# Macaron layer: quantized LoRA feed-forward, sixteen-head attention, feed-forward again

A Trainium2 kernel in Tile, and a series of changes to it. Each change is traced through the code, then its result is given.

The kernel keeps all eight batches of `x` in SBUF and runs a feed-forward stack, sixteen-head attention and the same feed-forward stack on each. After the loads and memsets, every step is a task with a time given to `at`; `run_tasks` emits the tasks sorted by time, 32 time units to a turn, and each turn handles two pairs of heads while feed-forward blocks of other batches fill the gaps. The PE writes PSUM tiles of the tags `scores` (two slots) and `g0`, `g1`, `acc0`, `acc1` (one slot each); VectorE, ScalarE and Pool do the norms, softmax and Gelu, and `exchange` finishes the transpose of the attention weights with DMAs. Semaphores and slot waits are derived from the order in which the tasks touch the tiles. The closing loop over `before` also chains the instructions of each engine in that order, so the scheduler cannot swap two of them.

## The reference

~~~python
import numpy as np
import jax
import jax.numpy as jnp
def _softmax(x, axis=-1):
    return jax.nn.softmax(x, axis=axis)
def _gelu(x):
    return jax.nn.gelu(x, approximate=True)
def _silu(x):
    return jax.nn.silu(x)
def _sigmoid(x):
    return jax.nn.sigmoid(x)
def _layernorm(x, axis=-1, eps=1e-05):
    m = jnp.mean(x, axis=axis, keepdims=True)
    v = jnp.var(x, axis=axis, keepdims=True)
    return (x - m) / jnp.sqrt(v + eps)
def _scatter_add(tgt, idx, src, axis=0):
    return tgt.at[idx].add(src)
def _segment_sum(src, seg, n):
    return jax.ops.segment_sum(src, seg, n)
kernel_name = 'mk_macaron_d1_jaxref_r8_1e36f4'
def setup_inputs(seed: int=0):
    np.random.seed(seed)
    _w = jnp.asarray
    def _L0_attn_setup():
        import jax, jax.numpy as jnp
        import numpy as np
        from math import sqrt
        DIM, RANK, NHEADS = (128, 64, 16)
        B, T = (2, 256)
        key = jax.random.key(seed)
        kx, kq, kk, kv = jax.random.split(key, 4)
        QK_a = sqrt(6.0 / (RANK + DIM))
        VO_a = sqrt(6.0 / (NHEADS * DIM + DIM))
        x = jax.random.normal(kx, (B, T, DIM), dtype=jnp.float32)
        Q = jax.random.uniform(kq, (NHEADS, RANK, DIM), jnp.float32, -QK_a, QK_a)
        K = jax.random.uniform(kk, (NHEADS, RANK, DIM), jnp.float32, -QK_a, QK_a)
        VO = jax.random.uniform(kv, (NHEADS, DIM, DIM), jnp.float32, -VO_a, VO_a)
        return {'x': x, 'Q': Q, 'K': K, 'VO': VO}
    _L0_attn_in = _L0_attn_setup()
    def _L0_ffn_setup():
        import jax, jax.numpy as jnp
        import numpy as np
        GROUP = 16
        EPS = 1e-05
        def _dequant(q, scale):
            w = q.astype(jnp.float32) / 7.5 - 1.0
            return w * jnp.repeat(scale, GROUP, axis=1)
        def _qlora_linear(x, q, scale, bias, la, lb):
            w = _dequant(q, scale)
            base = jnp.einsum('btd,od->bto', x, w) + bias
            lora = jnp.einsum('btr,or->bto', jnp.einsum('btd,rd->btr', x, la), lb)
            return base + lora
        def _layernorm(x, g, b):
            mu = jnp.mean(x, axis=-1, keepdims=True)
            var = jnp.mean(jnp.square(x - mu), axis=-1, keepdims=True)
            return (x - mu) * jax.lax.rsqrt(var + EPS) * g + b
        key = jax.random.key(seed)
        ks = jax.random.split(key, 6)
        D, R, B, T = (128, 32, 8, 512)
        x = jax.random.normal(ks[0], (B, T, D), dtype=jnp.float32)
        qweights = jax.random.randint(ks[1], (6, D, D), 0, 16, dtype=jnp.int32)
        scales = jax.random.uniform(ks[2], (6, D, D // GROUP), dtype=jnp.float32)
        biases = jax.random.normal(ks[3], (6, D), dtype=jnp.float32) * 0.02
        lora_a = jax.random.normal(ks[4], (6, R, D), dtype=jnp.float32) * 0.02
        lora_b = jax.random.normal(ks[5], (6, D, R), dtype=jnp.float32) * 0.02
        ln_gamma = jnp.ones((3, D), dtype=jnp.float32)
        ln_beta = jnp.zeros((3, D), dtype=jnp.float32)
        return {'x': x, 'qweights': qweights, 'scales': scales, 'biases': biases, 'lora_a': lora_a, 'lora_b': lora_b, 'ln_gamma': ln_gamma, 'ln_beta': ln_beta}
    _L0_ffn_in = _L0_ffn_setup()
    _d = {'L0_attn_x': _L0_attn_in['x'], 'L0_attn_Q': _L0_attn_in['Q'], 'L0_attn_K': _L0_attn_in['K'], 'L0_attn_VO': _L0_attn_in['VO'], 'L0_ffn_qweights': _L0_ffn_in['qweights'], 'L0_ffn_scales': _L0_ffn_in['scales'], 'L0_ffn_biases': _L0_ffn_in['biases'], 'L0_ffn_lora_a': _L0_ffn_in['lora_a'], 'L0_ffn_lora_b': _L0_ffn_in['lora_b'], 'L0_ffn_ln_gamma': _L0_ffn_in['ln_gamma'], 'L0_ffn_ln_beta': _L0_ffn_in['ln_beta']}
    _x0 = _d['L0_attn_x']
    _d['L0_attn_x'] = jax.random.normal(jax.random.fold_in(jax.random.key(seed), 1), (8, 512, 128), dtype=_x0.dtype)
    del _x0
    return _d
def reference(L0_attn_x, L0_attn_Q, L0_attn_K, L0_attn_VO, L0_ffn_qweights, L0_ffn_scales, L0_ffn_biases, L0_ffn_lora_a, L0_ffn_lora_b, L0_ffn_ln_gamma, L0_ffn_ln_beta):
    def _L0_attn_ref(x, Q, K, VO):
        import jax, jax.numpy as jnp
        import numpy as np
        from math import sqrt
        DIM, RANK, NHEADS = (128, 64, 16)
        B, T = (2, 256)
        dim = x.shape[-1]
        xq = jnp.einsum('btd,hrd->bthr', x, Q)
        xk = jnp.einsum('bud,hrd->buhr', x, K)
        scores = jnp.einsum('bthr,buhr->bthu', xq, xk) / sqrt(dim)
        attn = jax.nn.softmax(scores, axis=3)
        return jnp.einsum('bthu,bud,hde->bte', attn, x, VO)
    def _L0_ffn_ref(x, qweights, scales, biases, lora_a, lora_b, ln_gamma, ln_beta):
        import jax, jax.numpy as jnp
        import numpy as np
        GROUP = 16
        EPS = 1e-05
        def _dequant(q, scale):
            w = q.astype(jnp.float32) / 7.5 - 1.0
            return w * jnp.repeat(scale, GROUP, axis=1)
        def _qlora_linear(x, q, scale, bias, la, lb):
            w = _dequant(q, scale)
            base = jnp.einsum('btd,od->bto', x, w) + bias
            lora = jnp.einsum('btr,or->bto', jnp.einsum('btd,rd->btr', x, la), lb)
            return base + lora
        def _layernorm(x, g, b):
            mu = jnp.mean(x, axis=-1, keepdims=True)
            var = jnp.mean(jnp.square(x - mu), axis=-1, keepdims=True)
            return (x - mu) * jax.lax.rsqrt(var + EPS) * g + b
        h = x
        for blk in range(3):
            i0, i1 = (2 * blk, 2 * blk + 1)
            y = _qlora_linear(h, qweights[i0], scales[i0], biases[i0], lora_a[i0], lora_b[i0])
            y = _layernorm(y, ln_gamma[blk], ln_beta[blk])
            y = jax.nn.gelu(y, approximate=False)
            y = _qlora_linear(y, qweights[i1], scales[i1], biases[i1], lora_a[i1], lora_b[i1])
            h = y + h
        return h
    x = L0_attn_x
    x = x + 0.5 * _L0_ffn_ref(_layernorm(x, axis=-1), L0_ffn_qweights, L0_ffn_scales, L0_ffn_biases, L0_ffn_lora_a, L0_ffn_lora_b, L0_ffn_ln_gamma, L0_ffn_ln_beta)
    x = x + _L0_attn_ref(_layernorm(x, axis=-1), L0_attn_Q, L0_attn_K, L0_attn_VO)
    x = x + 0.5 * _L0_ffn_ref(_layernorm(x, axis=-1), L0_ffn_qweights, L0_ffn_scales, L0_ffn_biases, L0_ffn_lora_a, L0_ffn_lora_b, L0_ffn_ln_gamma, L0_ffn_ln_beta)
    return x
_drawn_inputs = setup_inputs
def setup_inputs(seed=0):
    import zlib
    import numpy as np
    out = dict(_drawn_inputs(seed))
    spreads = {'L0_ffn_ln_gamma': (1.0, 0.2), 'L0_ffn_ln_beta': (0.0, 0.1)}
    factors = {'L0_ffn_biases': 4.573, 'L0_ffn_lora_a': 5.124, 'L0_ffn_lora_b': 5.261}
    for name, (base, spread) in spreads.items():
        noise = np.random.default_rng([zlib.crc32(name.encode()), seed]).standard_normal(out[name].shape)
        drawn = base * np.exp(spread * noise) if base else spread * noise
        out[name] = jnp.asarray(drawn.astype(out[name].dtype))
    for name, factor in factors.items():
        out[name] = (out[name] * factor).astype(out[name].dtype)
    return out
~~~

## The kernel

This version passes the check below.

~~~python
import math
from contextlib import ExitStack
import concourse.bass as bass
import concourse.tile as tile
from concourse import mybir
from concourse.bass import ts
from concourse.masks import make_identity
from concourse._compat import with_exitstack
F32 = mybir.dt.float32
I32 = mybir.dt.int32
AF = mybir.ActivationFunctionType
ALU = mybir.AluOpType
AX = mybir.AxisListType
@with_exitstack
def kernel_body(
    ctx: ExitStack,
    tc: tile.TileContext,
    x: bass.AP,
    wq: bass.AP,
    wk: bass.AP,
    vo: bass.AP,
    qweights: bass.AP,
    scales: bass.AP,
    biases: bass.AP,
    lora_a: bass.AP,
    lora_b: bass.AP,
    ln_gamma: bass.AP,
    ln_beta: bass.AP,
    out: bass.AP,
):
    nc = tc.nc
    B, T, D = x.shape
    H, R, _ = wq.shape
    NL = qweights.shape[0]
    NB = NL // 2
    NG = scales.shape[2]
    GROUP = D // NG
    LR = lora_a.shape[1]
    P = 128
    NC = T // P
    Q4 = P // 32
    EPS = 1e-5
    HP = H // 2
    SUP = 32.0
    assert 2 * R == P and H % 2 == 0
    assert D == P and T == NC * P == 512
    const = ctx.enter_context(tc.tile_pool(name="const", bufs=1))
    work = ctx.enter_context(tc.tile_pool(name="work", bufs=3))
    small = ctx.enter_context(tc.tile_pool(name="small", bufs=8))
    psum = ctx.enter_context(tc.tile_pool(name="psum", bufs=1, space=bass.MemoryType.PSUM))
    def bank(name, tag):
        return psum.tile([P, NC, P], F32, tag=tag, name=name, bufs=1)
    ident = const.tile([P, P], F32, name="ident")
    make_identity(nc, ident)
    mhalf = const.tile([P, NC], F32, name="mhalf")
    nc.gpsimd.memset(mhalf, -0.5)
    vecs = const.tile([P, D], F32, name="vecs")
    nc.gpsimd.memset(vecs, 0.0)
    dummy = const.tile([P, 4], F32, name="dummy")
    nc.gpsimd.memset(dummy, 0.0)
    xs = [const.tile([P, NC, D], F32, name=f"x{b}") for b in range(B)]
    def load_x(b):
        nc.sync.dma_start(out=xs[b], in_=x[b].rearrange("(p c) d -> p c d", c=NC))
    q_i = const.tile([P, NL, D], I32, name="q_i")
    qk_sb = work.tile([P, 2, HP, D], F32, tag="eT", name="qk_sb", bufs=2)
    q_sb, k_sb = qk_sb[:, 0, :, :], qk_sb[:, 1, :, :]
    sc = const.tile([P, NL, NG], F32, name="sc")
    la = const.tile([LR, NL, D], F32, name="la")
    lb = const.tile([P, NL, LR], F32, name="lb")
    bias_bc = const.tile([P, NB, D], F32, name="bias_bc")
    vo_sb = const.tile([P, H, D], F32, name="vo_sb")
    groups = [(0, 2), (2, NL)]
    def load_q(l0, l1):
        nc.scalar.dma_start(
            out=q_i[:, l0:l1, :], in_=qweights.rearrange("l o d -> o l d")[:, l0:l1, :]
        )
    load_x(0)
    nc.scalar.dma_start(out=sc, in_=scales.rearrange("l o g -> o l g"))
    load_q(*groups[0])
    nc.sync.dma_start(out=lb, in_=lora_b.rearrange("l o r -> o l r"))
    nc.sync.dma_start(out=la, in_=lora_a.rearrange("l r d -> r l d"))
    load_q(*groups[1])
    nc.sync.dma_start(out=vecs[0:NL, :], in_=biases)
    nc.sync.dma_start(out=vecs[NL : NL + NB, :], in_=ln_gamma)
    nc.sync.dma_start(out=vecs[NL + NB : NL + 2 * NB, :], in_=ln_beta)
    nc.sync.dma_start(out=q_sb, in_=wq.rearrange("(g two) r d -> (two r) g d", two=2))
    nc.sync.dma_start(out=k_sb, in_=wk.rearrange("(g two) r d -> (two r) g d", two=2))
    nc.scalar.dma_start(
        out=bias_bc,
        in_=biases.rearrange("(k two) d -> two k d", two=2)[0].partition_broadcast(P),
    )
    load_x(1)
    load_x(2)
    nc.sync.dma_start(out=vo_sb, in_=vo.rearrange("h d e -> d h e"))
    for b in range(3, B):
        load_x(b)
    tasks = []
    def at(t, fn, *args):
        tasks.append((t, len(tasks), fn, args))
    def run_tasks():
        for _, _, fn, args in sorted(tasks, key=lambda x: x[:2]):
            fn(*args)
        tasks.clear()
    block = nc.cur_bb.bb.instructions
    begin = len(block)
    def table(fn):
        nc.scalar.activation(dummy[:, 0:1], dummy[:, 1:2], fn)
    warm = {}
    def busy(n):
        for _ in range(n):
            nc.tensor.transpose(warm["p"], ident, ident)
    def idle_bank(tag):
        if tag == "scores":
            p = psum.tile([P, 2, T], F32, tag=tag, name=f"warm_{tag}", bufs=2)
            warm["p"] = p[:, 0, :P]
        else:
            warm["p"] = bank(f"warm_{tag}", tag)[:, 0, :]
    cols = const.tile([P, NL + 2 * NB], F32, name="cols")
    ncol = NL + 2 * NB
    beta_at = NL + NB
    def columns():
        pt = bank("pt_cols", "g1")
        nc.tensor.transpose(pt[:, 0, :ncol], vecs[:ncol, :], ident[:ncol, :ncol])
        nc.scalar.copy(cols, pt[:, 0, :ncol])
    w = const.tile([P, NL, NG, GROUP], F32, name="w")
    wf = w.rearrange("p l g k -> p l (g k)")
    lbT = const.tile([LR, NL, P], F32, name="lbT")
    wT = const.tile([P, NL, P], F32, name="wT")
    class Weights:
        def __init__(self, l0, l1):
            self.l0, self.l1, self.n = l0, l1, l1 - l0
        def dequantized(self):
            l = slice(self.l0, self.l1)
            nc.vector.tensor_scalar(wf[:, l, :], q_i[:, l, :], 1.0 / 7.5, -1.0, ALU.mult, ALU.add)
            nc.vector.tensor_tensor(
                w[:, l], w[:, l],
                sc[:, l, :].unsqueeze(3).to_broadcast([P, self.n, NG, GROUP]), ALU.mult,
            )
        def lora_turn(self):
            self.pt = pt = bank(f"pt_lb{self.l0}", "acc1")
            for l in range(self.n):
                nc.tensor.transpose(pt[:LR, l, :], lb[:, self.l0 + l, :], ident)
        def lora_keep(self):
            nc.vector.tensor_copy(lbT[:, self.l0 : self.l1, :], self.pt[:LR, : self.n, :])
        def lora(self):
            self.pl = bank(f"pl{self.l0}", "acc1")
            for l in range(self.n):
                nc.tensor.matmul(
                    self.pl[:, l, :], lhsT=lbT[:, self.l0 + l, :], rhs=la[:, self.l0 + l, :],
                    start=True, stop=True,
                )
        def add(self):
            l = slice(self.l0, self.l1)
            nc.vector.tensor_tensor(wf[:, l, :], wf[:, l, :], self.pl[:, : self.n, :], ALU.add)
        def turn(self):
            pt = bank(f"pt_w{self.l0}", "acc1")
            for l in range(self.n):
                nc.tensor.transpose(pt[:, l, :], wf[:, self.l0 + l, :], ident)
            nc.scalar.copy(wT[:, self.l0 : self.l1, :], pt[:, : self.n, :])
    qT_w = const.tile([P, HP, P], F32, name="qT_w")
    kT_w = const.tile([P, HP, P], F32, name="kT_w")
    def projection_weights(src, dst, g0, scale, nm, t, t_keep):
        def turn():
            pt = bank(f"pt_{nm}{g0}", "acc1")
            for j in range(NC):
                nc.tensor.transpose(pt[:, j, :], src[:, g0 + j, :], ident)
            at_keep.append(pt)
        at_keep = []
        at(t, turn)
        at(t_keep, lambda: nc.scalar.mul(dst[:, g0 : g0 + NC, :], at_keep[0], scale))
    def transposed(src, name, tag):
        n = src.shape[1]
        p = bank(name, tag)
        for c in range(n):
            nc.tensor.transpose(p[:, c, :], src[:, c, :], ident)
        return p[:, :n, :]
    class Norm:
        def __init__(self, src, name, tag):
            self.src, self.name, self.tag = src, name, tag
        def stats(self):
            n = self.n = self.src.shape[1]
            st = small.tile([P, NC, 6], F32, tag="st", name=f"st_{self.name}")
            self.mv = small.tile([P, NC, 2], F32, tag="mv", name=f"mv_{self.name}")
            for c in range(n):
                nc.vector.bn_stats(out=st[:, c, :], in_=self.src[:, c, :])
            for c in range(n):
                nc.vector.bn_aggr(out=self.mv[:, c, :], in_=st[:, c, :])
        def root(self):
            n = self.n
            self.rstd = rstd = small.tile([P, NC], F32, tag="rstd", name=f"rstd_{self.name}")
            nc.gpsimd.tensor_scalar(rstd[:, :n], self.mv[:, :n, 1], EPS, None, ALU.add)
            nc.gpsimd.tensor_tensor(rstd[:, :n], rstd[:, :n], mhalf[:, :n], ALU.pow)
        def scale(self):
            z = work.tile([P, NC, D], F32, tag="z", name=f"z_{self.name}")
            for c in range(self.n):
                nc.vector.tensor_scalar(
                    z[:, c, :], self.src[:, c, :], self.mv[:, c, 0:1],
                    self.rstd[:, c : c + 1],
                    ALU.subtract, ALU.mult,
                )
            self.z = z[:, : self.n, :]
        def turn(self):
            self.p = transposed(self.z, f"p_{self.name}", self.tag)
    hTs = {}
    class Block:
        def __init__(self, f, k, b, tag):
            self.k, self.b, self.tag, self.name = k, b, tag, f"{f}_{k}_{b}"
        def first(self):
            self.py = bank(f"py{self.name}", self.tag)
            for c in range(NC):
                nc.tensor.matmul(
                    self.py[:, c, :], lhsT=hTs[self.b][:, c, :], rhs=wT[:, 2 * self.k, :],
                    start=True, stop=True,
                )
        def biased(self):
            y = work.tile([P, NC, D], F32, tag="y", name=f"y{self.name}")
            nc.vector.tensor_tensor(
                y, self.py, bias_bc[:, self.k, :].unsqueeze(1).to_broadcast([P, NC, D]), ALU.add
            )
            self.norm = Norm(y, self.name, self.tag)
            self.norm.stats()
        def root(self):
            self.norm.root()
        def scale(self):
            self.norm.scale()
        def turn(self):
            self.norm.turn()
        def gelu(self):
            k = self.k
            self.aT = work.tile([P, NC, P], F32, tag="aT", name=f"aT{self.name}")
            nc.scalar.activation(
                self.aT, self.norm.p, AF.Gelu,
                bias=cols[:, beta_at + k : beta_at + k + 1],
                scale=cols[:, NL + k : NL + k + 1],
            )
        def second(self):
            self.po = bank(f"po{self.name}", self.tag)
            nc.tensor.matmul(
                self.po, lhsT=wT[:, 2 * self.k + 1, :], rhs=self.aT, start=True, stop=True
            )
        def add(self):
            i = 2 * self.k + 1
            nc.vector.scalar_tensor_tensor(
                hTs[self.b], self.po, cols[:, i : i + 1], hTs[self.b], ALU.add, ALU.add
            )
    def ffn_start(n, f, b):
        hTs[b] = work.tile([P, NC, P], F32, tag="hT", name=f"hT{f}_{b}", bufs=4)
        nc.scalar.copy(hTs[b], n.p)
    def ffn_add(f, b, tag):
        ph = transposed(hTs[b], f"ph{f}_{b}", tag)
        nc.vector.scalar_tensor_tensor(xs[b], ph, 0.5, xs[b], ALU.mult, ALU.add)
        if f == 1:
            store(b)
    class Part:
        def __init__(self, f, b, c0, c1, tag):
            self.b, self.c = b, slice(c0, c1)
            self.n, self.tag, self.name = c1 - c0, tag, f"{f}_{b}_{c0}"
        def norm(self, src, kind):
            self.nm = Norm(src, f"{kind}{self.name}", self.tag)
            self.nm.stats()
        def root(self):
            self.nm.root()
        def scale(self):
            self.nm.scale()
        def turn(self):
            self.nm.turn()
        def start(self):
            h = work.tile([P, NC, P], F32, tag="hT", name=f"hT{self.name}", bufs=4)
            self.hT = h[:, : self.n, :]
            nc.scalar.copy(self.hT, self.nm.p)
        def bias(self, k):
            h = psum.tile([P, 2, T], F32, tag="scores", name=f"py{k}_{self.name}", bufs=2)
            self.py = h[:, 0, : self.n * D].rearrange("p (c d) -> p c d", c=self.n)
            nc.tensor.matmul(
                self.py, lhsT=ident[:, 2 * k : 2 * k + 1].to_broadcast([P, P]),
                rhs=vecs.unsqueeze(1).to_broadcast([P, self.n, D]),
                start=True, stop=False,
            )
        def first(self, k):
            for c in range(self.n):
                nc.tensor.matmul(
                    self.py[:, c, :], lhsT=self.hT[:, c, :], rhs=wT[:, 2 * k, :],
                    start=False, stop=c == self.n - 1,
                )
        def block_norm(self, k):
            self.norm(self.py, f"b{k}_")
        def gelu(self, k):
            a = work.tile([P, NC, P], F32, tag="aT", name=f"aT{k}_{self.name}")
            self.aT = a[:, : self.n, :]
            nc.scalar.activation(
                self.aT, self.nm.p, AF.Gelu,
                bias=cols[:, beta_at + k : beta_at + k + 1],
                scale=cols[:, NL + k : NL + k + 1],
            )
        def second(self, k):
            self.po = bank(f"po{k}_{self.name}", self.tag)[:, : self.n, :]
            nc.tensor.matmul(
                self.po, lhsT=wT[:, 2 * k + 1, :], rhs=self.aT, start=True, stop=True
            )
        def add(self, k):
            i = 2 * k + 1
            nc.vector.scalar_tensor_tensor(
                self.hT, self.po, cols[:, i : i + 1], self.hT, ALU.add, ALU.add
            )
        def end(self):
            self.ph = transposed(self.hT, f"ph{self.name}", self.tag)
        def sum(self):
            x = xs[self.b][:, self.c, :]
            nc.vector.scalar_tensor_tensor(x, self.ph, 0.5, x, ALU.mult, ALU.add)
    def lay_parts(f, b, times, t_block, lag, idle, then):
        HB, LAG = 5.5, 2.55
        for i in range(2):
            m = Part(f, b, 2 * i, 2 * i + 2, f"g{i}")
            for t, fn in zip(times[i], (
                lambda m=m: (m.norm(xs[b][:, m.c, :], "n"), m.root()), m.scale, m.turn, m.start,
                lambda m=m: m.bias(0),
            )):
                at(t, fn)
            for k in range(NB):
                t = t_block + HB * k + (0, lag if k == 0 else LAG)[i]
                at(t, m.first, k)
                at(t + 0.6, m.block_norm, k)
                at(t + 1.3, m.root)
                at(t + 2.5, m.scale)
                at(t + 3.0, m.turn)
                at(t + 3.6, m.gelu, k)
                at(t + 4.25, m.second, k)
                if k + 1 < NB:
                    at(t + 4.3, m.bias, k + 1)
                at(t + 5.0, m.add, k)
                if i == 0:
                    for dt, n in ((0.6, 3), (2.0, 2), (3.4, idle[k]), (4.9, 2)):
                        at(t + dt, busy, n)
            t = t_block + HB * NB + LAG * i
            at(t, m.end)
            at(t + 0.4, m.sum)
            then(m, t)
    exp_again = set()
    TURNS = B * HP // 2
    class Unit:
        def __init__(self, f, b):
            self.f, self.b, self.tag = f, b, f"g{f}"
            self.n = Norm(xs[b], f"n{f}_{b}", self.tag)
        def lay_start(self, times, tag=None):
            if tag:
                self.tag = self.n.tag = tag
            for at_n, (fn, *args) in zip(times, (
                (self.n.stats,), (self.n.root,), (self.n.scale,), (self.n.turn,),
                (ffn_start, self.n, self.f, self.b),
            )):
                at(at_n, fn, *args)
        def lay_blocks(self, s, i, first=None, kinds=range(4)):
            for k in range(NB):
                m = Block(self.f, k, self.b, self.tag)
                u, d, r, z = first if first and k == 0 else (s * SUP + x for x in T_FIRST[kinds[s % 4]][i])
                at(u, m.first)
                at(d, m.biased)
                at(r, m.root)
                at(z, m.scale)
                s += 1
                t = s * SUP
                p, g, o, a, e = (11.0, 11.2, 14.5, 14.6, 15.9) if s == TURNS else (
                    17.65 + 0.1 * i, 22.0 + 0.1 * i, 25.4 + 0.8 * i, 26.3 + 0.8 * i, 31.4
                )
                at(t + p, m.turn)
                at(t + g, m.gelu)
                exp_again.add(t + 22.3)
                at(t + o, m.second)
                at(t + a, m.add)
            at(t + e, ffn_add, self.f, self.b, self.tag)
    xTs, accs, part_of = {}, {}, {}
    def lay_attn_input(b, t):
        n = Norm(xs[b], f"an{b}", "g0")
        def keep():
            xTs[b] = work.tile([P, NC, P], F32, tag="xT", name=f"axT{b}", bufs=2)
            nc.scalar.copy(xTs[b], n.p)
        at(t - SUP + 32.1, n.stats)
        at(t + 1.0, n.root)
        at(t + 4.7, n.scale)
        at(t + 17.65, n.turn)
        at(t + 17.8, keep)
    T_SCORES = (0.2, 1.05, 5.35, 6.2, 10.5, 11.35, 15.65, 16.5)
    T_MAX = (1.15, 2.3, 6.3, 7.45, 11.45, 12.6, 16.6, 17.75)
    T_EXP = (2.4, 3.8, 7.6, 9.0, 12.7, 14.1, 17.9, 19.3)
    T_INV = (3.9, 5.3, 8.65, 10.3, 14.15, 15.4, 20.1, 20.6)
    T_POOL = (4.0, 5.4, 9.2, 10.4, 14.2, 15.5, 20.15, 20.65)
    T_ACT = (5.3, 5.9, 10.4, 11.0, 15.5, 16.1, 20.7, 21.3)
    T_TURN = (8.7, 10.4, 14.2, 15.5, 18.9, 20.5, 21.9, 23.2)
    T_EARLY, T_LATE = (28.8, 29.7, 32.3, 35.6), (31.4, 32.0, 33.8, 36.0)
    T_FIRST = (
        (T_EARLY, None), (T_EARLY, (24.2, 25.0, 26.8, 35.5)), (None, T_EARLY),
        ((25.5, 26.5, 28.5, 35.5), T_EARLY), (T_EARLY, T_LATE),
    )
    class Pair:
        def __init__(self, n):
            self.n, self.b, self.g = n, n // HP, n % HP
            self.name = f"{self.b}_{self.g}"
            self.last = n == B * HP - 1
        def qk_tile(self):
            self.qk = work.tile([P, 2, T], F32, tag="qk", name=f"qk{self.name}", bufs=2)
        def project(self, i, tag):
            if i == 0:
                self.qk_tile()
            self.pg = bank(f"p{'qk'[i]}{self.name}", tag)
            nc.tensor.matmul(
                self.pg, lhsT=(qT_w, kT_w)[i][:, self.g, :], rhs=xTs[self.b],
                start=True, stop=True,
            )
            pg = self.pg
            return lambda: nc.scalar.copy(self.qk[:, i, :], pg.rearrange("p c q -> p (c q)"))
        def lay_project(self, i, tag, t, t_keep):
            done = []
            at(t, lambda: done.append(self.project(i, tag)))
            at(t_keep, lambda: done[0]())
        def project_both(self):
            self.qk_tile()
            self.pg = psum.tile([P, 2, T], F32, tag="scores", name=f"pqk{self.name}", bufs=2)
            for i in range(2):
                nc.tensor.matmul(
                    self.pg[:, i, :], lhsT=(qT_w, kT_w)[i][:, self.g, :], rhs=xTs[self.b],
                    start=True, stop=True,
                )
        def keep_both(self):
            nc.scalar.copy(self.qk, self.pg)
        def project_part(self, j, i, tag):
            pg = bank(f"p{'qk'[j]}{self.name}_{i}", tag)[:, :2, :]
            nc.tensor.matmul(
                pg, lhsT=(qT_w, kT_w)[j][:, self.g, :], rhs=xTs[self.b][:, 2 * i : 2 * i + 2, :],
                start=True, stop=True,
            )
            nc.scalar.copy(self.qk[:, j, ts(i, T // 2)], pg.rearrange("p c q -> p (c q)"))
        def v_tile(self):
            self.v = work.tile([P, NC, 2, D], F32, tag="v", name=f"v{self.name}", bufs=2)
        def value(self, p, c):
            nc.tensor.matmul(
                p, lhsT=xTs[self.b][:, c, :], rhs=vo_sb[:, 2 * self.g : 2 * self.g + 2, :],
                start=True, stop=True,
            )
        def values(self):
            self.v_tile()
            self.pv = psum.tile([P, NC, 2, D], F32, tag="scores", name=f"pv{self.name}", bufs=2)
            for c in range(NC):
                self.value(self.pv[:, c, :, :], c)
        def keep_values(self):
            nc.scalar.copy(self.v, self.pv)
        def lay_half_values(self, i, tag, t, t_keep):
            p = []
            def products():
                if i == 0:
                    self.v_tile()
                p.append(bank(f"pv{self.name}_{i}", tag))
                for c in range(2):
                    self.value(p[0][:, 2 * c : 2 * c + 2, :], 2 * i + c)
            at(t, products)
            at(t_keep, lambda: nc.scalar.copy(
                self.v[:, 2 * i : 2 * i + 2, :, :].rearrange("p c h d -> p (c h) d"), p[0]
            ))
        def scores(self, c):
            if c == 0:
                self.nm = small.tile([P, NC, 2], F32, tag="nm", name=f"nm{self.name}")
                self.den = small.tile([P, NC, 2], F32, tag="den", name=f"den{self.name}")
                self.rden = small.tile([P, NC, 2], F32, tag="rden", name=f"rden{self.name}")
                self.ps, self.e = {}, {}
            ps = psum.tile([P, 2, T], F32, tag="scores", name=f"ps{self.name}_{c}", bufs=2)
            for j in range(2):
                rows = slice(j * R, (j + 1) * R)
                nc.tensor.matmul(
                    ps[:, j, :], lhsT=self.qk[rows, 0, ts(c, P)], rhs=self.qk[rows, 1, :],
                    start=True, stop=True,
                )
            self.ps[c] = ps
        def maxima(self, c):
            nc.vector.tensor_reduce(self.nm[:, c, :], self.ps[c], AX.X, ALU.max, negate=True)
        def exps(self, c):
            e = work.tile([P, 2, T], F32, tag="e", name=f"e{self.name}_{c}", bufs=4)
            for j in range(2):
                nc.scalar.activation(
                    e[:, j, :], self.ps[c][:, j, :], AF.Exp,
                    bias=self.nm[:, c, j : j + 1], accum_out=self.den[:, c, j : j + 1],
                )
            self.e[c] = e
        def inverse(self, c):
            nc.vector.reciprocal(self.rden[:, c, :], self.den[:, c, :])
        def divide(self, c, j, engine):
            e, r = self.e[c][:, j, :], self.rden[:, c, j : j + 1]
            if engine == "pool":
                nc.gpsimd.tensor_scalar(e, e, r, None, ALU.mult)
            else:
                nc.scalar.activation(e, e, AF.Copy, scale=r)
        def turn(self, c):
            if c == 0:
                self.tr = work.tile(
                    [P, Q4, 2 * NC, NC, 32], F32, tag="tr", name=f"tr{self.name}", bufs=2
                )
            nc.vector.transpose(
                self.tr[:, :, :, c, :],
                self.e[c].rearrange("p h (k j r) -> p j (h k) r", j=Q4, r=32),
            )
        def exchange(self):
            self.eT = work.tile(
                [P, Q4, 2 * NC, P], F32, tag="eT", name=f"eT{self.name}", bufs=2
            )
            for s in range(Q4):
                for i in range(Q4):
                    j = (i + s) % Q4
                    queue = nc.scalar if self.last and i % 2 else nc.sync
                    queue.dma_start(
                        out=self.eT[32 * j : 32 * (j + 1), i, :, :].rearrange("p a q -> p (a q)"),
                        in_=self.tr[32 * i : 32 * (i + 1), j, :, :, :].rearrange(
                            "p a c r -> p (a c r)"
                        ),
                    )
        def attend(self, j, k, tiles):
            first = self.g == 0 and j == 0 and k == 0
            if first:
                accs[self.b] = [
                    psum.tile([P, T], F32, tag=f"acc{i}", name=f"acc{i}_{self.b}", bufs=1)
                    for i in range(2)
                ]
            end = self.g == HP - 1 and k == NC - 1
            for i in range(tiles):
                rows = slice(i * P // tiles, (i + 1) * P // tiles)
                nc.tensor.matmul(
                    accs[self.b][i], lhsT=self.v[rows, k, j, :],
                    rhs=self.eT[rows, :, j * NC + k, :], start=first,
                    stop=end and (j == 1 or i == 1)
                    or self.b == B - 1 and i == 1 and self.g == HP - 3 and j == 0 and k == NC - 1,
                )
    def by_chunks(p, n=NC):
        return p.rearrange("p (i c q) -> p i c q", i=Q4, q=32)
    def attn_copy(b, a):
        a.append(work.tile([P, T], F32, tag="a", name=f"a{b}", bufs=1))
        nc.scalar.copy(a[0], accs[b][1])
    def attn_add(b, a):
        oT = work.tile([P, NC, P], F32, tag="oT", name=f"oT{b}", bufs=2)
        nc.vector.tensor_tensor(
            oT.rearrange("p c (i q) -> p i c q", q=32), by_chunks(accs[b][0]), by_chunks(a[0]),
            ALU.add,
        )
        def turn():
            po = transposed(oT, f"pot{b}", "acc1")
            nc.vector.tensor_tensor(xs[b], xs[b], po, ALU.add)
        return turn
    def lay_last_sum(b, t, times):
        for i in range(2):
            c = slice(2 * i, 2 * i + 2)
            oT = work.tile([P, NC, P], F32, tag="oT", name=f"oT{b}_{i}", bufs=2)[:, :2, :]
            p = []
            at(t, lambda i=i, c=c, oT=oT: (nc.scalar.copy if i else nc.vector.tensor_copy)(
                oT.rearrange("p c (i q) -> p i c q", q=32), by_chunks(accs[b][0])[:, :, c, :],
            ))
            at(t + times[i][0], lambda i=i, oT=oT, p=p: p.append(
                transposed(oT, f"pot{b}_{i}", f"g{i}")
            ))
            at(t + times[i][1], lambda c=c, p=p: nc.vector.tensor_tensor(
                xs[b][:, c, :], xs[b][:, c, :], p[0], ALU.add
            ))
    def lay_other_sum(b, t):
        a = work.tile([P, NC, P], F32, tag="oT", name=f"other{b}", bufs=2)
        at(t, lambda: nc.scalar.copy(
            a.rearrange("p c (i q) -> p i c q", q=32), by_chunks(accs[b][1])
        ))
        def add():
            p = transposed(a, f"pother{b}", "g0")
            nc.vector.tensor_tensor(xs[b], xs[b], p, ALU.add)
        at(t + 1.5, add)
    pairs = [Pair(n) for n in range(B * HP)]
    def lay_turn(s):
        t = s * SUP
        two = pairs[2 * s : 2 * s + 2]
        last = s == TURNS - 1
        for x in range(2 * NC):
            m, c = two[x // NC], x % NC
            early = last and x > NC + 1
            at(t + T_SCORES[x], m.scores, c)
            at(t + T_MAX[x], m.maxima, c)
            at(t + (T_EXP[x] if not early else 17.9 + 1.4 * (c - 2)), m.exps, c)
            at(t + (T_INV[x] if not early else 20.1 + 1.2 * (c - 2)), m.inverse, c)
            at(t + (T_POOL[x] if not early else 20.2 + 1.2 * (c - 2)), m.divide, c, 0, "pool")
            at(t + (T_ACT[x] if not early else 20.3 + 1.25 * (c - 2)), m.divide, c, 1, "act")
            at(t + (T_TURN[x] if not early else 21.5 + 1.3 * (c - 2)), m.turn, c)
        at(t + 16.4, two[0].exchange)
        at(t + (24.5 if not last else 22.9), two[1].exchange)
        if not last:
            a, b = pairs[2 * s + 2], pairs[2 * s + 3]
            for m, u in ((a, 21.9), (b, 27.0)):
                at(t + u, m.project_both)
                at(t + u + 1.7, m.keep_both)
        if s:
            at(t + (23.6 if not last else 22.0), two[0].values)
            at(t + (25.3 if not last else 23.7), two[0].keep_values)
        at(t + (29.7 if not last else 23.8), two[1].values)
        at(t + (31.4 if not last else 25.6), two[1].keep_values)
        if s:
            a, b = pairs[2 * s - 2], pairs[2 * s - 1]
            for m, j, u in ((a, 0, 1.9), (a, 1, 7.1), (b, 0, 12.2)):
                for k in range(NC):
                    at(t + u + 0.43 * k, m.attend, j, k, 2)
            for k in range(NC):
                at(t + 18.5 + 0.43 * k, b.attend, 1, k, 1)
        if s and s % (HP // 2) == 0:
            r = s // (HP // 2) - 1
            done, a = [], []
            at(t + 17.85, attn_copy, r, a)
            at(t + 24.4, lambda: done.append(attn_add(r, a)))
            at(t + 26.9, lambda: done[0]())
    def store(b):
        nc.sync.dma_start(out=out[b].rearrange("(p c) d -> p c d", c=NC), in_=xs[b])
    T0 = -33.0
    at(T0 + 0.1, table, AF.Gelu)
    at(T0 + 1.4, idle_bank, "acc0")
    at(T0 + 1.5, busy, 18)
    at(T0 + 6.0, busy, 4)
    at(T0 + 9.65, columns)
    for (l0, l1), times in zip(groups, (
        (5.4, 5.5, 6.1, 6.55, 7.3, 7.8), (8.3, 9.0, 10.0, 11.4, 12.5, 12.65)
    )):
        m = Weights(l0, l1)
        for t, fn in zip(
            times, (m.dequantized, m.lora_turn, m.lora_keep, m.lora, m.add, m.turn)
        ):
            at(T0 + t, fn)
    for (t, t_keep), (src, dst, g0, scale, nm) in zip((
        (17.55, 18.0), (20.0, 20.4), (23.05, 23.4), (26.0, 26.1)
    ), (
        (q_sb, qT_w, 0, 1.0 / math.sqrt(D), "q"), (k_sb, kT_w, 0, 1.0, "k"),
        (q_sb, qT_w, NC, 1.0 / math.sqrt(D), "q"), (k_sb, kT_w, NC, 1.0, "k"),
    )):
        projection_weights(src, dst, g0, scale, nm, T0 + t, T0 + t_keep)
    def input_part(m, t):
        def keep():
            if m.c.start == 0:
                xTs[m.b] = work.tile([P, NC, P], F32, tag="xT", name=f"axT{m.b}", bufs=2)
            nc.scalar.copy(xTs[m.b][:, m.c, :], m.nm.p)
        at(t + 0.8, m.norm, xs[m.b][:, m.c, :], "an")
        at(t + 1.6, m.root)
        at(t + 2.9, m.scale)
        at(t + 3.6, m.turn)
        at(t + 4.1, keep)
    lay_parts(
        0, 0, [[T0 + t for t in times] for times in (
            (3.7, 6.4, 7.2, 7.6, 7.5), (4.3, 7.7, 8.2, 8.6, 9.6)
        )],
        T0 + 8.7, 2.55, (2, 2, 2), input_part,
    )
    at(T0 + 27.3, table, AF.Exp)
    for t in (26.6, 28.0, 29.9, 30.8):
        at(T0 + t, busy, 6)
    for t in (5.3, 10.4, 15.6, 16.4 + 15.5):
        at(t, busy, 8)
    pairs[0].qk_tile()
    for i in range(2):
        for j, tm, tag in zip((1, 0), ((-3.6, -3.5), (-1.1, 0.1))[i], ("acc1", f"g{i}")):
            at(tm, pairs[0].project_part, j, i, tag)
    pairs[1].lay_project(0, "g1", 2.4, 3.72)
    pairs[1].lay_project(1, "acc1", 3.2, 3.74)
    pairs[0].lay_half_values(0, "acc1", 9.5, 10.3)
    pairs[0].lay_half_values(1, "acc1", 13.0, 15.4)
    for s in range(TURNS):
        lay_turn(s)
    for b, times, first in (
        (1, (-3.3, -2.9, -1.6, 1.95, 3.7), (4.5, 4.9, 6.4, 8.6)),
        (2, (-1.5, -1.4, 3.5, 7.1, 8.9), (9.45, 11.1, 12.5, 15.6)),
    ):
        m = Unit(0, b)
        m.lay_start(times, f"g{b - 1}")
        m.lay_blocks(-1, b - 1, first, (4,) * 4)
    Q = HP // 2
    for b in range(B):
        if b:
            lay_attn_input(b, (b * Q - 1) * SUP)
        if b > 2:
            s = (b - 1) * Q - 1
            t = s * SUP
            m = Unit(0, b)
            m.lay_start((t + 0.1, t + 1.1, t + 5.8, t + 24.0, t + 24.7))
            m.lay_blocks(s, 0)
        if b < B - 1:
            s = (b + 1) * Q + 1
            t = s * SUP
            m = Unit(1, b)
            m.lay_start((t + 0.1, t + 1.1, t + 4.7, t + 17.65, t + 17.85))
            m.lay_blocks(s, 1)
    for t in sorted(x for x in exp_again if x < (TURNS - 1) * SUP):
        at(t, table, AF.Exp)
    t = TURNS * SUP
    a, b = pairs[-2:]
    for i in range(2 * NC):
        at(t + 10.0 + 0.43 * i, a.attend, i // NC, i % NC, 1)
        at(t + 26.0 + 0.43 * i, b.attend, i // NC, i % NC, 1)
    lay_other_sum(B - 1, t + 14.0)
    E = t + 30.0
    def store_part(m, t):
        at(t + 0.8, lambda: nc.sync.dma_start(
            out=out[m.b].rearrange("(p c) d -> p c d", c=NC)[:, m.c, :], in_=xs[m.b][:, m.c, :]
        ))
    at(t + 25.8, idle_bank, "scores")
    at(t + 25.9, busy, 12)
    lay_last_sum(B - 1, E, ((0.9, 1.4), (1.0, 2.4)))
    lay_parts(
        1, B - 1, [[E + t for t in times] for times in (
            (1.8, 3.7, 4.2, 4.6, 1.5), (2.8, 4.8, 5.3, 5.7, 1.6)
        )],
        E + 5.0, 1.4, (6, 6, 6), store_part,
    )
    at(E + 1.65, idle_bank, "acc1")
    at(E + 1.7, busy, 18)
    run_tasks()
    end = len(block)
    before = {}
    for i in list(block)[begin:end]:
        if i.engine in before:
            tc.add_manual_dep(
                i, before[i.engine],
                mybir.DependencyInfo(mybir.DependencyClass.NoSync, mybir.DependencyReason.DATA),
                reason="order of the tasks",
            )
        before[i.engine] = i.name
_INS = [
    "L0_attn_x",
    "L0_attn_Q",
    "L0_attn_K",
    "L0_attn_VO",
    "L0_ffn_qweights",
    "L0_ffn_scales",
    "L0_ffn_biases",
    "L0_ffn_lora_a",
    "L0_ffn_lora_b",
    "L0_ffn_ln_gamma",
    "L0_ffn_ln_beta",
]
def kernel(**inputs):
    import numpy as _np
    import concourse.bacc as _bacc
    import concourse.tile as _tile
    from concourse import mybir as _mybir
    from concourse.bass_utils import run_bass_kernel_spmd as _run
    nc = _bacc.Bacc("TRN2", target_bir_lowering=False, num_devices=1)
    arrays, args = {}, []
    for name in _INS:
        a = _np.ascontiguousarray(inputs[name])
        arrays[f"in_{name}_dram"] = a
        args.append(
            nc.dram_tensor(
                f"in_{name}_dram", a.shape, _mybir.dt.from_np(a.dtype), kind="ExternalInput"
            ).ap()
        )
    shape = inputs["L0_attn_x"].shape
    args.append(nc.dram_tensor("out_0_dram", shape, F32, kind="ExternalOutput").ap())
    with _tile.TileContext(nc) as tc:
        kernel_body(tc, *args)
    r = _run(nc, [arrays], core_ids=[0])
    return r.results[0]["out_0_dram"]
~~~

## The check

Each version is built for the chip and then run in the instruction-level simulator with its race detector on. The run must end, and the outputs must be finite and agree with the reference within bounds. A version can fail by a data race (a PSUM bank conflict among them), a semaphore race, a deadlock, NaN or inf, wrong values, a read of memory that it has not written, or a refusal by the build. The simulator fills memory that was never written with NaN and refuses most reads of bytes that still belong to an earlier tile. Tile gives a tile its slot at its first write; tiles of one tag take their slots in the order in which the code first writes them, while other ready work may be reordered; a deadlock over slots is found when the kernel is built.

## Change 1, to the kernel above

~~~diff
--- before.py
+++ after.py
@@ -336,7 +336,6 @@
             at(t + 0.4, m.sum)
             then(m, t)
     exp_again = set()
-    TURNS = B * HP // 2
     class Unit:
         def __init__(self, f, b):
             self.f, self.b, self.tag = f, b, f"g{f}"
@@ -359,15 +358,12 @@
                 at(z, m.scale)
                 s += 1
                 t = s * SUP
-                p, g, o, a, e = (11.0, 11.2, 14.5, 14.6, 15.9) if s == TURNS else (
-                    17.65 + 0.1 * i, 22.0 + 0.1 * i, 25.4 + 0.8 * i, 26.3 + 0.8 * i, 31.4
-                )
-                at(t + p, m.turn)
-                at(t + g, m.gelu)
+                at(t + 17.65 + 0.1 * i, m.turn)
+                at(t + 22.0 + 0.1 * i, m.gelu)
                 exp_again.add(t + 22.3)
-                at(t + o, m.second)
-                at(t + a, m.add)
-            at(t + e, ffn_add, self.f, self.b, self.tag)
+                at(t + 25.4 + 0.8 * i, m.second)
+                at(t + 26.3 + 0.8 * i, m.add)
+            at(t + T_END[i], ffn_add, self.f, self.b, self.tag)
     xTs, accs, part_of = {}, {}, {}
     def lay_attn_input(b, t):
         n = Norm(xs[b], f"an{b}", "g0")
@@ -391,6 +387,7 @@
         (T_EARLY, None), (T_EARLY, (24.2, 25.0, 26.8, 35.5)), (None, T_EARLY),
         ((25.5, 26.5, 28.5, 35.5), T_EARLY), (T_EARLY, T_LATE),
     )
+    T_END = (31.4, 31.4)
     class Pair:
         def __init__(self, n):
             self.n, self.b, self.g = n, n // HP, n % HP
@@ -565,6 +562,7 @@
             nc.vector.tensor_tensor(xs[b], xs[b], p, ALU.add)
         at(t + 1.5, add)
     pairs = [Pair(n) for n in range(B * HP)]
+    TURNS = B * HP // 2
     def lay_turn(s):
         t = s * SUP
         two = pairs[2 * s : 2 * s + 2]
@@ -681,7 +679,7 @@
             m = Unit(1, b)
             m.lay_start((t + 0.1, t + 1.1, t + 4.7, t + 17.65, t + 17.85))
             m.lay_blocks(s, 1)
-    for t in sorted(x for x in exp_again if x < (TURNS - 1) * SUP):
+    for t in sorted(exp_again):
         at(t, table, AF.Exp)
     t = TURNS * SUP
     a, b = pairs[-2:]
~~~

The change drops the special timing that `lay_blocks` gave the block at `s == TURNS`, takes the `ffn_add` time from a new `T_END`, moves `TURNS` down, and issues every `exp_again` table load. Two things are to be checked: whether every tile of tag `g1` around `ffn_add` and `lay_last_sum` can be read before the next takes its slot, and whether `TURNS` and `T_END` are bound before `lay_blocks` runs.

`Unit(1, 6)` has tag `g1` and starts its blocks at `s` = 29. After three blocks `s` is 32 and `t` is 1024, so `at(t + T_END[i], ffn_add, ...)` lands at 1055.4. `lay_last_sum` runs with `E` = 1054. For `i` = 1 it transposes `oT` into `pot7_1`, also tag `g1`, at 1055.0, and the `nc.vector.tensor_tensor` that reads this tile is a task of 1056.4. `bank` gives the tag `bufs=1`.

So `pot7_1` holds the only slot when the transposes of `ph1_6` need it. The slot comes free after the VectorE add of 1056.4. The loop over `before` keeps VectorE in task order, so that add stands behind the `scalar_tensor_tensor` of `ffn_add`. That instruction reads `ph1_6`, whose transposes wait for the slot. One slot, one holder and one waiter close the circle.

The names are sound: `T_END` and `TURNS` are both assigned above the first calls of `lay_turn` and `lay_blocks`. The slot circle alone stops the build.

Verdict: it deadlocks.

Result: the version deadlocked.

~~~text
DeadlockException: Deadlock detected!
Tile ph1_6_8556 (needed by I-8557, InstMatmult from kernel.py::175) is waiting for a slot of tag 'g1' of pool 'psum' (bufs=1); all of that tag's slots are held by pot7_1_8553.
If the tiles on a line above must be live at the same time, raise bufs= for their tag or give some of them another tag.
  line 748, in kernel: with _tile.TileContext(nc) as tc:
~~~

## Change 2, to the kernel above

~~~diff
--- before.py
+++ after.py
@@ -374,8 +374,8 @@
         def keep():
             xTs[b] = work.tile([P, NC, P], F32, tag="xT", name=f"axT{b}", bufs=2)
             nc.scalar.copy(xTs[b], n.p)
-        at(t - SUP + 32.1, n.stats)
-        at(t + 1.0, n.root)
+        at(t - SUP + 29.3, n.stats)
+        at(t + 0.2, n.root)
         at(t + 4.7, n.scale)
         at(t + 17.65, n.turn)
         at(t + 17.8, keep)
@@ -386,7 +386,7 @@
     T_POOL = (4.0, 5.4, 9.2, 10.4, 14.2, 15.5, 20.15, 20.65)
     T_ACT = (5.3, 5.9, 10.4, 11.0, 15.5, 16.1, 20.7, 21.3)
     T_TURN = (8.7, 10.4, 14.2, 15.5, 18.9, 20.5, 21.9, 23.2)
-    T_EARLY, T_LATE = (28.8, 29.7, 32.3, 35.6), (31.4, 32.0, 33.8, 36.0)
+    T_EARLY, T_LATE = (28.9, 29.7, 32.3, 35.6), (31.4, 32.0, 33.8, 36.0)
     T_FIRST = (
         (T_EARLY, None), (T_EARLY, (24.2, 25.0, 26.8, 35.5)), (None, T_EARLY),
         ((25.5, 26.5, 28.5, 35.5), T_EARLY), (T_EARLY, T_LATE),
~~~

The change moves `n.stats` and `n.root` in `lay_attn_input` to earlier times and sets the first entry of `T_EARLY` from 28.8 to 28.9. Two things are to be checked: whether `Block.first` at the `T_EARLY` time reads `hTs[b]` after the preceding `Block.add`, and whether `n.stats` reads `xs[b]` after the `ffn_add` that completes it.

`Block.add` writes `hTs[b]` at 26.3 of its turn for `i` = 0 and at 27.1 for `i` = 1. The next `Block.first` with `T_EARLY` comes at 28.9 of the same turn, so it reads the updated `hTs[b]`, and the `po` tile of the same tag has been read too. This place holds.

For `b` of 3 or more, `Unit(0, b)` begins at `s` = 4(b - 1) - 1, and after three blocks `s` is 4b - 2. Its `ffn_add`, which adds the feed-forward result into `xs[b]`, is a task of (4b - 2) × 32 + 31.4. `lay_attn_input` has `t` = (4b - 1) × 32, so `n.stats` now stands at (4b - 2) × 32 + 29.3, before that write. For `b` = 1 the times are 93.3 and 95.4.

Dependencies follow this order: `ffn_add` waits for the `bn_stats` reads, so there is no race. `self.mv` and `rstd` describe the raw input, while `n.scale` at `t + 4.7` reads the updated `xs[b]`. Batches 1 and 3 to 7 enter attention with a wrong mean and scale, and the output is wrong.

Verdict: it gives wrong values.

Result: the version gave wrong values.

~~~text
output 0 (8, 512, 128): relative error 6.200e-01 (under 2e-2 is asked for); farthest at (5, 32, 5): -20.730100631713867 for -1.5633039474487305
~~~

## Change 3, to the kernel above

~~~diff
--- before.py
+++ after.py
@@ -578,19 +578,25 @@
             at(t + (T_INV[x] if not early else 20.1 + 1.2 * (c - 2)), m.inverse, c)
             at(t + (T_POOL[x] if not early else 20.2 + 1.2 * (c - 2)), m.divide, c, 0, "pool")
             at(t + (T_ACT[x] if not early else 20.3 + 1.25 * (c - 2)), m.divide, c, 1, "act")
-            at(t + (T_TURN[x] if not early else 21.5 + 1.3 * (c - 2)), m.turn, c)
-        at(t + 16.4, two[0].exchange)
+            u = 21.5 + 1.3 * (c - 2) if early else T_TURN[x]
+            if last and x in (2, 3):
+                u = 11.4 + 1.15 * (x - 2)
+            at(t + u, m.turn, c)
+        at(t + (16.4 if not last else 12.58), two[0].exchange)
         at(t + (24.5 if not last else 22.9), two[1].exchange)
         if not last:
             a, b = pairs[2 * s + 2], pairs[2 * s + 3]
-            for m, u in ((a, 21.9), (b, 27.0)):
+            for m, u, d in ((a, 21.9, 23.6), (b, 27.0, 28.7)) if s else (
+                (a, 19.0, 20.68), (b, 21.9, 22.5)
+            ):
                 at(t + u, m.project_both)
-                at(t + u + 1.7, m.keep_both)
+                at(t + d, m.keep_both)
         if s:
-            at(t + (23.6 if not last else 22.0), two[0].values)
-            at(t + (25.3 if not last else 23.7), two[0].keep_values)
-        at(t + (29.7 if not last else 23.8), two[1].values)
-        at(t + (31.4 if not last else 25.6), two[1].keep_values)
+            at(t + (23.6 if not last else 19.6), two[0].values)
+            at(t + (25.3 if not last else 20.4), two[0].keep_values)
+        u, d = (20.2, 22.0) if last else (29.7, 31.4) if s else (23.6, 25.3)
+        at(t + u, two[1].values)
+        at(t + d, two[1].keep_values)
         if s:
             a, b = pairs[2 * s - 2], pairs[2 * s - 1]
             for m, j, u in ((a, 0, 1.9), (a, 1, 7.1), (b, 0, 12.2)):
~~~

The change moves two `turn` calls, the first `exchange` and both `values` steps earlier in the last turn, and `project_both`, `keep_both` and `values` earlier in turn zero. Two things are to be checked: whether each moved `scores` tile finds its slot's last read issued earlier, and whether `exchange` follows all four writes of `tr` and the last `attend` on its `eT` slot.

Tag `scores` has two slots. In turn zero the tiles of `x` = 6 and 7 are last read by `exps` at 17.9 and 19.3. `project_both` of pair 2 at 19.0 takes the slot read at 17.9, pair 3 at 21.9 the one read at 19.3, and `values` at 23.6 the one that `keep_both` read at 20.68. In the last turn `values` at 19.6 follows the read at 17.9, and `values` at 20.2 the read at 19.3. Every releasing read is an earlier task, so the per-engine chains form no circle.

In the last turn `two[0]` writes `tr` at 8.7, 10.4, 11.4 and 12.55. The two moved writes follow their last `divide`, at 10.4 and 11.0. `exchange` at 12.58 comes after all four, and the tracked read of `tr` makes its DMAs wait for VectorE. Its `eT` slot was pair 60's, last read by `attend` at 7.1 + 3 × 0.43 = 8.39. The `v` slots rewritten at 20.4 and 22.0 were last read at 8.39 and 19.79. The `qk` slots that `keep_both` rewrites at 20.68 and 22.5 of turn zero were last read by `scores` at 6.2 and 16.5. Both places hold.

Verdict: it passes the check.

Result: the version passed the check.

## Change 4, to the kernel above

~~~diff
--- before.py
+++ after.py
@@ -336,7 +336,6 @@
             at(t + 0.4, m.sum)
             then(m, t)
     exp_again = set()
-    TURNS = B * HP // 2
     class Unit:
         def __init__(self, f, b):
             self.f, self.b, self.tag = f, b, f"g{f}"
@@ -359,15 +358,12 @@
                 at(z, m.scale)
                 s += 1
                 t = s * SUP
-                p, g, o, a, e = (11.0, 11.2, 14.5, 14.6, 15.9) if s == TURNS else (
-                    17.65 + 0.1 * i, 22.0 + 0.1 * i, 25.4 + 0.8 * i, 26.3 + 0.8 * i, 31.4
-                )
-                at(t + p, m.turn)
-                at(t + g, m.gelu)
+                at(t + 17.65 + 0.1 * i, m.turn)
+                at(t + 22.0 + 0.1 * i, m.gelu)
                 exp_again.add(t + 22.3)
-                at(t + o, m.second)
-                at(t + a, m.add)
-            at(t + e, ffn_add, self.f, self.b, self.tag)
+                at(t + 25.4 + 0.8 * i, m.second)
+                at(t + 26.3 + 0.8 * i, m.add)
+            at(t + T_END[i], ffn_add, self.f, self.b, self.tag)
     xTs, accs, part_of = {}, {}, {}
     def lay_attn_input(b, t):
         n = Norm(xs[b], f"an{b}", "g0")
@@ -391,6 +387,7 @@
         (T_EARLY, None), (T_EARLY, (24.2, 25.0, 26.8, 35.5)), (None, T_EARLY),
         ((25.5, 26.5, 28.5, 35.5), T_EARLY), (T_EARLY, T_LATE),
     )
+    T_END = (31.4, 31.4)
     class Pair:
         def __init__(self, n):
             self.n, self.b, self.g = n, n // HP, n % HP
@@ -565,6 +562,7 @@
             nc.vector.tensor_tensor(xs[b], xs[b], p, ALU.add)
         at(t + 1.5, add)
     pairs = [Pair(n) for n in range(B * HP)]
+    TURNS = B * HP // 2
     def lay_turn(s):
         t = s * SUP
         two = pairs[2 * s : 2 * s + 2]
~~~

The change drops the special timing in `lay_blocks` for `s == TURNS`, takes the `ffn_add` time from a new `T_END`, and moves `TURNS` down, keeping the filter on `exp_again`. Two things are to be checked: whether `TURNS` and `T_END` are bound before their first use, and whether the `g1` tiles of `ffn_add` and `lay_last_sum` are each read before the next needs the slot.

`T_END` is assigned right below `T_FIRST`, and `TURNS` right below `pairs`. Both stand above `for s in range(TURNS)`, the first `lay_blocks` call and the filter `x < (TURNS - 1) * SUP`. The functions that name them run only after that, so both are bound.

Without the branch for `s == TURNS`, the last block of `Unit(1, 6)` uses the common times. It ends at `s` = 32, so `ffn_add` with tag `g1` is a task of 1024 + 31.4 = 1055.4. `lay_last_sum` with `E` = 1054 writes `pot7_1`, also `g1`, at 1055.0 and adds it into `xs[7]` at 1056.4. `bank` gives `g1` one slot.

The order is then: `pot7_1` takes the slot; the transposes of `ph1_6` wait for it; the `scalar_tensor_tensor` of `ffn_add` waits for those transposes; the add that reads `pot7_1` stands behind it in the VectorE chain built from `before`; and the slot is released only by that add. Each waits on the next and the last on the first, so the schedule cannot be completed.

Verdict: it deadlocks.

Result: the version deadlocked.

~~~text
DeadlockException: Deadlock detected!
Tile ph1_6_8554 (needed by I-8555, InstMatmult from kernel.py::175) is waiting for a slot of tag 'g1' of pool 'psum' (bufs=1); all of that tag's slots are held by pot7_1_8551.
If the tiles on a line above must be live at the same time, raise bufs= for their tag or give some of them another tag.
  line 748, in kernel: with _tile.TileContext(nc) as tc:
~~~
